# A change to a kernel

A Trainium2 kernel in raw Bass. Each change is traced through the code before it is run; then its result is given, and at the end why.

## The inputs

From the reference program:

~~~python
kernel_name = 'mk_adaln_d2_jaxref_r8_e98f23'
~~~

The reference program's inputs, by name, type and shape:

~~~text
L0_attn_x: float32 [8, 256, 128]
L0_attn_w_q: float32 [128, 1024]
L0_attn_w_kv: float32 [128, 1024]
L0_attn_w_proj: float32 [64, 1]
L0_attn_ln_local_g: float32 [64]
L0_attn_ln_local_b: float32 [64]
L0_attn_ln_global_g: float32 [64]
L0_attn_ln_global_b: float32 [64]
L0_attn_w_out: float32 [1024, 128]
L0_attn_b_out: float32 [128]
L0_ffn_gate_w: float32 [4, 128, 2730]
L0_ffn_gate_b: float32 [4, 2730]
L0_ffn_up_w: float32 [4, 128, 2730]
L0_ffn_up_b: float32 [4, 2730]
L0_ffn_down_w: float32 [4, 2730, 128]
L0_ffn_down_b: float32 [4, 128]
L0_ffn_router_w: float32 [128, 4]
L0_c: float32 [8, 128]
L0_wmod: float32 [128, 768]
L1_attn_Wq: float32 [128, 128]
L1_attn_bq: float32 [128]
L1_attn_Wk: float32 [128, 128]
L1_attn_bk: float32 [128]
L1_attn_Wv: float32 [128, 128]
L1_attn_bv: float32 [128]
L1_attn_Wo: float32 [128, 128]
L1_attn_bo: float32 [128]
L1_attn_rel_bias: float32 [32, 16]
L1_attn_W1: float32 [128, 128]
L1_attn_b1: float32 [128]
L1_attn_W2: float32 [128, 128]
L1_attn_b2: float32 [128]
L1_ffn_Wg: float32 [128, 16]
L1_ffn_w1: float32 [16, 128, 512]
L1_ffn_w2: float32 [16, 512, 128]
L1_c: float32 [8, 128]
L1_wmod: float32 [128, 768]
~~~

## The kernel

This version passes the check below. Parts that the changes do not touch are left out, as marked.

~~~python
from contextlib import ExitStack
import concourse.bass as bass
from concourse import mybir
import numpy as np
F32 = mybir.dt.float32
F32R = mybir.dt.float32r
BF16 = mybir.dt.bfloat16
U32 = mybir.dt.uint32
I32 = mybir.dt.int32
ALU = mybir.AluOpType
ACT = mybir.ActivationFunctionType
X = mybir.AxisListType.X
P = 128
NB, NT, D = 8, 256, 128
TILES = NT // P
TOK = NB * NT
H0, DH0 = 16, 64
HP = H0 // 2
INNER = H0 * DH0
SEG = 16
NSEG = NT // SEG
# ... lines 22 to 31 left out
KEYS = (NSEG + P, NSEG + 2 * P)
# ... lines 33 to 38 left out
CONST = {}
# ... lines 40 to 45 left out
T_STEPS, R_STEPS, SEG_STEPS, G_STEPS = 13, 7, 4, 3
# ... lines 47 to 80 left out
class Bank:
# ... lines 82 to 84 left out
    def index(self, name, slot):
        early = [x for x, kind in self.order if kind == "E"]
        late = [x for x, kind in self.order if kind == "L"]
# ... lines 88 to 98 left out
    def wait_full(self, eng, name, slot):
        eng.wait_ge(self.full, self.index(name, slot) + 1)
# ... lines 101 to 110 left out
    for slot in range(6, NB + 1):
# ... lines 112 to 116 left out
def prob_at(t, e):
    return 2 * t * KEYS[0] + e * KEYS[t]
# ... lines 119 to 122 left out
def layer0_attention(nc, io, keep):
    with ExitStack() as ctx:
        def sb(name, shape, dt=F32):
            return ctx.enter_context(nc.sbuf_tensor(name, shape, dt))
        def sem(name):
            return ctx.enter_context(nc.semaphore(name))
# ... lines 129 to 132 left out
        ident = cst("ident")
# ... lines 134 to 160 left out
        V = sb("V", [P, 2, TILES, INNER])
        wmod = V[:].rearrange("p a t c -> p (a t c)")[:, 0:12 * D].rearrange("p (l n) -> p l n", l=2)
# ... lines 163 to 171 left out
        gc = sb("gc", [P, 4, DH0])
        gsq = sb("gsq", [P, 4, DH0])
        gst = sb("gst", [P, 3, 4])
        gk = sb("gk", [P, 4, DH0])
        gv = sb("gv", [32, 2, HP, P])
        kT = sb("kT", [P, 2, HP, KW])
        qt = sb("qt", [P, 2, NT])
        qr = sb("qr", [P, 2, NT])
        negmax = sb("negmax", [P, 2, TILES, 2])
        Z = sb("Z", [P, 2, TILES, 2])
# ... lines 182 to 188 stand in the diff
        bn2 = sb("bn2", [P, TILES, 6])
        mv2 = sb("mv2", [P, TILES, 2])
        rs2 = sb("rs2", [P, TILES])
        h2 = sb("h2", [P, TILES, D])
        h2T = sb("h2T", [P, NT])
# ... lines 194 to 200 left out
        pos = sb("pos", [P, TILES, E0])
        hp_ = sb("hotpos", [P, 2, TILES, E0])
        slotf = sb("slotf", [P, 2, TILES])
        ew = sb("ew", [P, 3, TILES])
# ... lines 205 to 211 left out
        O = ctx.enter_context(nc.psum_tensor("O", [P, 512], F32))
# ... lines 213 to 215 left out
        cast = sem("cast"); half_set = sem("half_set"); gv_zero = sem("gv_zero");
        pt_zero = sem("pt_zero"); seen_zero = sem("seen_zero"); rl_set = sem("rl_set"); zero_set = sem("zero_set")
# ... lines 218 to 220 left out
        x_in = sem("x_in"); modb_in = (sem("modb_in0"), sem("modb_in1")); wq_in = sem("wq_in")
# ... lines 222 to 226 left out
        lg_mul = sem("lg_mul"); lg_red = sem("lg_red"); seg_step = sem("seg_step"); seg_exp = sem("seg_exp")
        wk_done = sem("wk_done")
        g_step = sem("g_step"); g_sq = sem("g_sq"); g_norm = sem("g_norm")
        gv_in = sem("gv_in")
# ... lines 231 to 242 stand in the diff
            for name, _ in b.order:
                where[name] = (b, t)
        n_w, n_wq, n_small = 5, 4, 2
        block = ctx.enter_context(nc.Block())
        @block.sync
        def _(sp):
# ... lines 249 to 263 left out
            sp.dma_start(wq[:, 0], io["w_q"]).then_inc(wq_in, 16)
            w_halves = io["w_q"].rearrange("p (h s d) -> p h s d", s=2, d=DH0 // 2)
            q_halves = wq[:, 1].rearrange("p (h s d) -> p h s d", s=2, d=DH0 // 2)
            for s in range(2):
                sp.dma_start(q_halves[:, :, s], w_halves[:, :, 1 - s]).then_inc(wq_in, 16)
            sp.dma_start(wout[:], io["w_out"].rearrange("(c p) n -> p c n", p=P)).then_inc(wq_in, 16)
# ... lines 270 to 274 left out
            for e in range(E0):
                sp.dma_start(io["list0"][e * TOK:(e + 1) * TOK].rearrange("(p a r) d -> p a (r d)", p=P, r=2), zero[:, None, :].broadcast_to([P, TOK // P // 2, 256])).then_inc(filled, 16)
            sp.dma_start(io["list1"][0:TOK].rearrange("(p a r) d -> p a (r d)", p=P, r=2), zero[:, None, :].broadcast_to([P, TOK // P // 2, 256])).then_inc(filled, 16)
            sp.wait_ge(gv_zero, 1)
            def pooled_values(b, bp):
                sp.wait_ge(g_norm, 3 * (b + 1))
                if not known_zero(b - 1):
                    sp.wait_ge(o_mm, HP * (b - 1))
# ... lines 283 to 296 left out
        def _(pe):
# ... lines 298 to 320 left out
            def kv_mm(slot, b, bp, t, n):
                if t == 0 and n == 0:
                    bank1.wait_emptied(pe, "hT", slot)
                bank, a = use(f"kv{t}{n}", slot)
                pe.matmul(a[:], hT[:, bp, t * P:(t + 1) * P], wkv[:, n * 512:(n + 1) * 512],
                          start=True, stop=True).then_inc(bank.full, 1)
# ... lines 327 to 353 left out
            def kT_mm(slot, b, bp, c):
                if c == 0:
                    pe.wait_ge(kv_norm, 6 * (b + 1))
                bank, a = use(f"kT{c}", slot)
                for u in range(2):
                    for k in range(TILES):
                        mm = pe.transpose(a[:, u * NT + k * P:u * NT + (k + 1) * P],
                                          V[:, bp, k, (2 * c + u) * P:(2 * c + u + 1) * P], ident)
                mm.then_inc(bank.full, 1)
            def q_proj(n, bp, hp):
                if not known_zero(n):
                    pe.wait_ge(q_rot, n)
                for s in range(2):
                    mm = pe.matmul(Q[:, s * NT:(s + 1) * NT], wq[:, s, hp * P:(hp + 1) * P], hT[:, bp, :],
                                   start=True, stop=True)
                mm.then_inc(q_mm, 1)
            def scores(n, b, bp, hp):
                if hp == 0:
                    bank1.wait_emptied(pe, "kT3", b - 1)
                    bank0.wait_emptied(pe, "gkT", b - 1)
                pe.wait_ge(q_sum, n + 1)
                if not known_zero(n):
                    pe.wait_ge(s_exp, 4 * n)
                for e, at in ((0, 0), (1, SCOLS - P)):
                    pe.matmul(S[:, e, M_AT[e]:SCOLS], identb[:], maskb[:, at:at + SCOLS - M_AT[e]], start=True, stop=False,
                              skip_group_check=True)
                for t, e, to, lo, w in ((1, 0, 0, NSEG, KEYS[1]), (1, 1, 0, 0, KEYS[1]), (0, 0, 0, NSEG, P), (0, 1, 0, 0, KEYS[0]),
                                        (0, 0, P, 0, NSEG)):
                    head = slice(e * DH0, (e + 1) * DH0)
                    mm = pe.matmul(S[:, e, S_AT[t] + to:S_AT[t] + to + w], qr[head, hp % 2, t * P:(t + 1) * P],
                                   kT[head, bp, hp, lo:lo + w], start=False, stop=(t == 0), skip_group_check=True)
# ... lines 385 to 391 stand in the diff
                    for i, (t, kt) in enumerate(((0, 0), (1, 0), (1, 1))):
                        at = prob_at(t, e) + (0 if e == 0 else NSEG) + kt * P
                        pe.transpose(PT[:, e, i * P:(i + 1) * P], prob[:, pb, at:at + P], ident)
                    at = prob_at(e, 1) - NSEG
                    mm = pe.transpose(PT[0:2 * NSEG, e, 3 * P:4 * P], prob[:, pb, at:at + 2 * NSEG], ident)
                mm.then_inc(pT_mm, 1)
            def av(n, b, bp, hp):
                pb = hp % 2
                if hp == 0:
                    pe.wait_ge(gv_in, 128 * (b + 1))
# ... lines 402 to 422 stand in the diff
                for t in range(TILES):
                    for hp in range(HP):
                        mm = pe.matmul(a[:, t * P:(t + 1) * P], attT[:, hp, t * P:(t + 1) * P], wout[:, hp, :],
                                       start=(hp == 0), stop=(hp == HP - 1))
                mm.then_inc(bank.full, 1)
            def h2T_mm(slot, b):
                pe.wait_ge(h2_done, b + 1)
                bank, a = use("h2T", slot)
                for t in range(TILES):
                    mm = pe.transpose(a[:, t * P:(t + 1) * P], h2[:, t, :], ident)
                mm.then_inc(bank.full, 1)
            def router_mm(slot, b):
                bank0.wait_emptied(pe, "h2T", slot)
                bank, a = use("router", slot)
                for t in range(TILES):
                    mm = pe.matmul(a[:, t * E0:(t + 1) * E0], h2T[:, t * P:(t + 1) * P], rw[:], start=True, stop=True)
                mm.then_inc(bank.full, 1)
            def pos_mm(slot, b):
                pe.wait_ge(t_step, T_STEPS * b + 9)
                bank, a = use("pos", slot)
                for t in range(TILES):
                    pe.matmul(a[:, t * E0:(t + 1) * E0], cst("before"), both[:, t, :], start=True, stop=False)
                    mm = pe.matmul(a[:, t * E0:(t + 1) * E0], cst("ones"), seen[:, t, :], start=False, stop=True)
                mm.then_inc(bank.full, 1)
            def slot_program(slot, bp):
                heads, early, late, _ = parts(slot)
                np_ = 1 - bp
                for hp in range(HP):
                    n = slot * HP + hp
                    if hp == 0 and early:
                        hT_mm(slot, slot + 1)
# ... lines 454 to 497 stand in the diff
            pe.matmul(Q[:, 0:E0], cst("ones"), seen[:, TILES, :], start=True, stop=True).then_inc(count_mm, 1)
        @block.scalar
        def _(act):
# ... lines 501 to 503 left out
            act.copy(relt[:], Q[0:H1, :]).then_inc(rel_out, 1)
            def exponentials(n, hp):
                act.wait_ge(s_max, n + 1)
                for t in (1, 0):
                    for e in range(2):
                        act.activation(prob[:, hp % 2, prob_at(t, e):prob_at(t, e) + KEYS[t]],
                                       S[:, e, S_AT[t]:S_AT[t] + KEYS[t]], ACT.Exp,
                                       bias=negmax[:, hp % 2, t, e:e + 1],
                                       accum_out=Z[:, hp % 2, t, e:e + 1]).then_inc(s_exp, 1)
            def slot_program(slot, bp):
                heads, early, late, _ = parts(slot)
                np_ = 1 - bp
                b, l = slot + 1, slot - 1
                for hp in range(HP):
                    n = slot * HP + hp
                    if early and hp == 0:
                        bank1.wait_full(act, "hT", slot)
                        if not known_zero(b - 1):
# ... lines 522 to 527 stand in the diff
                        if not (isinstance(m, int) and m < 2):
# ... lines 529 to 545 stand in the diff
                            bank.wait_full(act, f"kv{t}{k}", slot)
                            if k == 0 and not known_zero(b):
                                act.wait_ge(kv_r, 2 * b + t - 1)
                            act.copy(kvraw[:, t, k * 512:(k + 1) * 512], a[:]).then_inc(bank.drained, 1)
                    if early and hp in (2, 3):
# ... lines 551 to 553 left out
                    if early and hp == 4:
                        bank0.wait_emptied(act, "lgT", slot)
                        act.activation(seg[:, 1, :], seg[:, 0, :], ACT.Exp).then_inc(seg_exp, 1)
                    if late and hp == 4:
                        bank0.wait_full(act, "h2T", slot)
                        if not known_zero(l):
# ... lines 560 to 573 stand in the diff
                                act.wait_ge(s_mm, HP * (b - 1))
                            act.copy(kT[:, np_, 2 * c:2 * c + 2, NSEG:KEYS[1]],
                                     a[:].rearrange("p (u k) -> p u k", u=2)).then_inc(bank.drained, 1)
            over_slots(act, slot_program)
        @block.vector
        def _(dve):
            dve.memset(PT[:], 0.0).then_inc(pt_zero, 1)
            dve.memset(gv[:], 0.0).then_inc(gv_zero, 1)
# ... lines 582 to 595 left out
            for k, (sc, ga) in enumerate(((MCA, MGA), (MCB, MGB))):
# ... lines 597 to 612 left out
            def layernorm1(b):
                if not known_zero(b):
                    dve.wait_ge(ln_step, 6 * b)
                take_waits(dve, taken)
                xr = rows(xt, b)
                for t in range(TILES):
                    i = dve.bn_stats(bn[:, t, :], xr[:, t, :])
                i.then_inc(ln_step, 1)
                dve.wait_ge(ln_step, 6 * b + 1)
                take_waits(dve, taken)
                for t in range(TILES):
                    i = dve.bn_aggr(mv[:, t, :], bn[:, t, :])
                i.then_inc(ln_step, 1)
                dve.wait_ge(ln_step, 6 * b + 2)
                dve.tensor_scalar(rs[:], mv[:, :, 1], EPS, None, ALU.add).then_inc(ln_step, 1)
# ... lines 628 to 639 left out
            def heads_of(a):
                return a.rearrange("p (h d) -> p h d", d=DH0)
# ... lines 642 to 706 left out
            def pooled_norm(slot, b):
                bank0.wait_full(dve, "G", slot)
                if not known_zero(b):
                    dve.wait_ge(g_norm, 3 * b)
                G4 = heads_of(A0[:, 0:256])
                dve.tensor_reduce(gst[:, 0, :], G4, X, ALU.add).then_inc(g_step, 1)
                dve.wait_ge(g_step, G_STEPS * b + 1)
                dve.scalar_tensor_tensor(out=gc[:], in0=gst[:, 0, :, None].broadcast_to([P, 4, DH0]), scalar=-1.0 / DH0,
                                         in1=G4, op0=ALU.mult, op1=ALU.add).then_inc(bank0.drained, 1)
                dve.wait_ge(g_sq, b + 1)
                dve.tensor_reduce(gst[:, 1, :], gsq[:], X, ALU.add).then_inc(g_step, 1)
                dve.wait_ge(g_step, G_STEPS * b + 2)
                dve.tensor_scalar(gst[:, 2, :], gst[:, 1, :], 1.0 / DH0, EPS, ALU.mult, ALU.add).then_inc(g_step, 1)
            def pooled_keys(slot, b, bp):
                bank0.wait_full(dve, "gkT", slot)
                if not known_zero(b - 1):
                    dve.wait_ge(s_mm, HP * (b - 1))
# ... lines 724 to 727 left out
                i.then_inc(bank0.drained, 1)
            def residual(slot, b):
                bank0.wait_full(dve, "out", slot)
                if not known_zero(b):
                    dve.wait_ge(r_step, R_STEPS * b)
                dve.tensor_tensor(res[:], A0[:, 0:NT].rearrange("p (t d) -> p t d", t=TILES),
                                  bout[:, None, :].broadcast_to([P, TILES, D]), ALU.add).then_inc(bank0.drained, 1)
                bank0.wait_emptied(dve, "out", slot)
# ... lines 736 to 750 left out
            def mlp_rows(slot, b):
                dve.wait_ge(ln2_rstd, b + 1)
                if not known_zero(b):
                    dve.wait_ge(scat, 64 * b)
                    bank0.wait_emptied(dve, "h2T", slot - 1)
                for t in range(TILES):
                    i = dve.tensor_scalar(h2[:, t, :], rows(x1, b)[:, t, :], mv2[:, t, 0:1], rs2[:, t:t + 1],
                                          ALU.subtract, ALU.mult)
                i.then_inc(r_step, 1)
                dve.wait_ge(r_step, R_STEPS * b + 6)
                dve.tensor_tensor(h2[:], h2[:], mods(b, MCB), ALU.mult).then_inc(r_step, 1)
                dve.wait_ge(r_step, R_STEPS * b + 7)
                dve.tensor_tensor(h2[:], h2[:], mods(b, MSB), ALU.add).then_inc(h2_done, 1)
            def choose(slot, b):
                T = T_STEPS * b
                bank1.wait_full(dve, "router", slot)
                if known_zero(b):
                    dve.wait_ge(rl_set, 1)
                    dve.wait_ge(seen_zero, 1)
                else:
                    dve.wait_ge(t_step, T)
                dve.tensor_copy(rl[:, :, 0:E0], A1[:, 0:TILES * E0].rearrange("p (t e) -> p t e", t=TILES))\
                    .then_inc(bank1.drained, 1)
                bank1.wait_emptied(dve, "router", slot)
                dve.wait_ge(rl_set, 1)
                take_waits(dve, taken)
                for t in range(TILES):
                    i = dve.max(top[:, t, :], rl[:, t, :])
                i.then_inc(t_step, 1)
                dve.wait_ge(t_step, T + 1)
# ... lines 781 to 784 left out
                i.then_inc(t_step, 1)
                dve.wait_ge(t_step, T + 2)
                dve.tensor_copy(topf[:], topi[:, :, 0:2]).then_inc(t_step, 1)
                dve.tensor_tensor(ew[:, 0, :], top[:, :, 1], top[:, :, 0], ALU.subtract).then_inc(t_step, 1)
                dve.wait_ge(t_step, T + 3)
                for k in range(2):
                    i = dve.tensor_tensor(hot[:, k], cst("iota")[:, None, 0:E0].broadcast_to([P, TILES, E0]),
                                          topf[:, :, k:k + 1].broadcast_to([P, TILES, E0]), ALU.is_equal)
                i.then_inc(t_step, 1)
                dve.wait_ge(t_step, T + 5)
                dve.tensor_tensor(both[:], hot[:, 0], hot[:, 1], ALU.add).then_inc(t_step, 1)
                dve.tensor_copy(seen[:, 0, :], seen[:, TILES, :]).then_inc(t_step, 1)
                dve.wait_ge(t_step, T + 7)
                dve.tensor_tensor(seen[:, 1, :], seen[:, TILES, :], both[:, 0, :], ALU.add).then_inc(t_step, 1)
                dve.wait_ge(t_step, T + 8)
                dve.tensor_tensor(seen[:, 2, :], seen[:, 1, :], both[:, 1, :], ALU.add).then_inc(t_step, 1)
            def list_places(slot, b):
                T = T_STEPS * b
                bank0.wait_full(dve, "pos", slot)
                dve.scalar_tensor_tensor(out=pos[:], in0=cst("iota")[:, None, 0:E0].broadcast_to([P, TILES, E0]),
                                         scalar=float(TOK), in1=A0[:, 0:TILES * E0].rearrange("p (t e) -> p t e", t=TILES),
                                         op0=ALU.mult, op1=ALU.add).then_inc(bank0.drained, 1)
                bank0.wait_emptied(dve, "pos", slot)
                for k in range(2):
                    i = dve.tensor_tensor(hp_[:, k], hot[:, k], pos[:], ALU.mult)
                i.then_inc(t_step, 1)
                dve.wait_ge(t_step, T + 10)
                dve.tensor_reduce(slotf[:], hp_[:], X, ALU.add).then_inc(t_step, 1)
                dve.wait_ge(t_exp, b + 1)
                dve.tensor_scalar(ew[:, 2, :], ew[:, 1, :], 1.0, None, ALU.add).then_inc(t_step, 1)
                dve.wait_ge(t_step, T + 12)
                dve.reciprocal(mixw[:, bass.ds(b * TILES, TILES), 0:1], ew[:, 2, :, None]).then_inc(t_step, 1)
                dve.wait_ge(t_step, T + 13)
# ... lines 818 to 821 left out
                dve.tensor_tensor(mixw[:, bass.ds(b * TILES, TILES), 1:2], mixw[:, bass.ds(b * TILES, TILES), 0:1],
                                  ew[:, 1, :, None], ALU.mult).then_inc(slot_out, 1)
            def slot_program(slot, bp):
                heads, early, late, norm = parts(slot)
                np_ = 1 - bp
                b, l = slot + 1, slot - 1
                for hp in range(HP):
                    n = slot * HP + hp
                    last = heads if hp > 0 else late
# ... lines 831 to 889 stand in the diff
                    dve.wait_ge(q_sum, n)
                dve.tensor_tensor(qt[:].rearrange("p s q -> p (s q)"), Q[:], cst("rotq"), ALU.mult).then_inc(q_rot, 1)
                dve.wait_ge(q_rot, n + 1)
                if not (isinstance(n, int) and n < 2):
                    dve.wait_ge(s_mm, n - 1)
                dve.tensor_tensor(qr[:, buf, :], qt[:, 0, :], qt[:, 1, :], ALU.add).then_inc(q_sum, 1)
            dve.wait_ge(const_in, 16)
            dve.tensor_copy(identb[:], ident).then_inc(cast, 1)
            dve.tensor_copy(maskb[:], cst("mask")).then_inc(cast, 1)
            dve.wait_ge(x_in, 16)
            layernorm1(0)
# ... lines 901 to 918 left out
        def _(pool):
# ... lines 920 to 922 left out
            def heads_of(a):
                return a.rearrange("p (h d) -> p h d", d=DH0)
            def per_head(a):
                return a[:, None, :].broadcast_to([P, H0, DH0])
            def swap_rotate(slot, b, t):
                bank0.wait_emptied(pool, f"kv{t}0", slot)
# ... lines 929 to 937 left out
            def logit_products(b, t):
# ... lines 939 to 941 left out
                pool.tensor_tensor(heads_of(wk[:, t, :]), heads_of(kvr[:, t, :]), per_head(wproj[:]), ALU.mult).then_inc(lg_mul, 1)
            def normalise(b, bp):
                pool.wait_ge(kv_ss, 3 * (b + 1))
                pool.tensor_tensor(krs[:].rearrange("p t h -> p (t h)"), krs[:].rearrange("p t h -> p (t h)"),
                                   half[:],
                                   ALU.pow).then_inc(kv_rstd, 1)
                pool.wait_ge(kv_rstd, b + 1)
                if not known_zero(b - 1):
                    pool.wait_ge(o_mm, HP * (b - 1))
                for t in range(TILES):
                    pool.tensor_tensor(heads_of(V[:, bp, t, :]), heads_of(kvc[:, t, :]),
                                       krs[:, t, :, None].broadcast_to([P, H0, DH0]), ALU.mult).then_inc(kv_norm, 1)
                for t in range(TILES):
                    pool.wait_ge(kv_norm, 6 * b + 1 + t)
                    pool.tensor_tensor(heads_of(V[:, bp, t, :]), heads_of(V[:, bp, t, :]), per_head(lng[:, 0, :]),
                                       ALU.mult).then_inc(kv_norm, 1)
                if not known_zero(b):
                    for t in range(TILES):
                        pool.wait_ge(kv_norm, 6 * b + 3 + t)
                        pool.tensor_tensor(heads_of(V[:, bp, t, :]), heads_of(V[:, bp, t, :]), per_head(lng[:, 1, :]),
                                           ALU.add).then_inc(kv_norm, 1)
            def weigh(slot, b):
                bank1.wait_emptied(pool, "pkT", slot)
                for t in range(TILES):
                    pool.wait_ge(lg_red, 2 * b + t + 1)
                    pool.tensor_tensor(heads_of(wk[:, t, :]), heads_of(kvr[:, t, :]),
                                       pk[:, t, :, None].broadcast_to([P, H0, DH0]), ALU.mult).then_inc(wk_done, 1)
            def normalise_pooled(slot, b):
                pool.wait_ge(g_step, G_STEPS * (b + 1))
                pool.tensor_tensor(gst[:, 2, :], gst[:, 2, :], half[:, 0:4], ALU.pow).then_inc(g_rstd, 1)
                pool.wait_ge(g_rstd, b + 1)
                if not known_zero(b):
                    pool.wait_ge(gv_in, 128 * b)
                    bank0.wait_emptied(pool, "gkT", slot - 1)
                pool.tensor_tensor(gk[:], gc[:], gst[:, 2, :, None].broadcast_to([P, 4, DH0]), ALU.mult).then_inc(g_norm, 1)
                for k, op in ((2, ALU.mult), (3, ALU.add)):
                    pool.wait_ge(g_norm, 3 * b + k - 1)
                    pool.tensor_tensor(gk[:], gk[:], lng[:, k, None, :].broadcast_to([P, 4, DH0]), op).then_inc(g_norm, 1)
            def slot_program(slot, bp):
                heads, early, late, norm = parts(slot)
                np_ = 1 - bp
                b, l = slot + 1, slot - 1
                for hp in range(HP):
                    n = slot * HP + hp
                    if early and hp in (1, 2):
                        swap_rotate(slot, b, hp - 1)
                        logit_products(b, hp - 1)
# ... lines 989 to 1002 stand in the diff
                        for k in range(2):
# ... lines 1004 to 1011 stand in the diff
            pool.wait_ge(scat, 64 * NB)
def expert_tiles(eng, ntiles, tile):
    for e in range(E0):
# ... lines 1015 to 1021 left out
def layer0_experts(nc, io, keep):
    LAG, BUFS = 3, 4
    with ExitStack() as ctx:
        def sb(name, shape, dt=F32):
            return ctx.enter_context(nc.sbuf_tensor(name, shape, dt))
        def ps(name, shape):
            return ctx.enter_context(nc.psum_tensor(name, shape, F32))
        def sem(name):
            return ctx.enter_context(nc.semaphore(name))
# ... lines 1031 to 1033 left out
        ident = keep["const"][:, CONST["ident"][0]:CONST["ident"][0] + P]
# ... lines 1035 to 1268 left out
    def wait_full(self, eng, name, slot):
        eng.wait_ge(self.full, self.index(name, slot) + 1)
# ... lines 1271 to 1273 left out
    for slot in range(-1, LOOP_FROM):
# ... lines 1275 to 1278 left out
    for slot in range(LOOP_FROM + 4, NB + 2):
# ... lines 1280 to 1286 left out
def layer1_attention(nc, io, keep):
    with ExitStack() as ctx:
        def sb(name, shape, dt=F32):
            return ctx.enter_context(nc.sbuf_tensor(name, shape, dt))
        def ps(name, shape):
            return ctx.enter_context(nc.psum_tensor(name, shape, F32))
        def sem(name):
            return ctx.enter_context(nc.semaphore(name))
# ... lines 1295 to 1297 left out
        ident, x1 = cst("ident"), keep["x1"]
# ... lines 1299 to 1320 left out
        V = sb("V_1", [P, 2, 2, D])
        negmax = sb("negmax1", [P, 2, 2])
        Z = sb("Z_1", [P, 4, 2])
        rZ = sb("rZ_1", [P, 4, 2])
        prob = sb("prob1", [P, 4, 2, NT])
        pT = sb("pT_1", [P, 2, 4 * P])
        att = sb("att1", [P, 2, D])
        attT = sb("attT1", [P, NT])
# ... lines 1329 to 1337 left out
        h2T = sb("h2T_1", [P, NT])
# ... lines 1339 to 1352 left out
        O = [ps(f"O_1{k}", [P, 512]) for k in range(2)]
# ... lines 1354 to 1361 left out
        pT_mm = sem("pT_mm"); recip = sem("recip"); p_done = sem("p_done"); pT_out = sem("pT_out"); B_mm = sem("B_mm"); B_out = sem("B_out"); o_mm = sem("o_mm")
# ... lines 1363 to 1372 left out
        def _(sp):
# ... lines 1374 to 1383 left out
            def slot_program(slot, bp):
                heads, E, A, Bp = phases(slot)
# ... lines 1386 to 1415 left out
        def _(pe):
# ... lines 1417 to 1445 left out
            def av(n, slot, b, bp, u):
                pair, qb = u // 2, u % 2
                pe.wait_ge(pT_out, n + 1)
                if u == 0:
                    bankE.wait_emptied(pe, "vT", slot - 1)
                    if not known_zero(b - 1):
                        pe.wait_ge(dA, NA * (b - 2) + 1)
                for e in range(2):
                    hh = 2 * pair + e
                    to = qb * D + hh * DH1
                    for kb in range(2):
                        mm = pe.matmul(O[bp][:, to:to + DH1], pT[:, u % 2, (2 * e + kb) * P:(2 * e + kb + 1) * P],
                                       V[:, bp, kb, hh * DH1:(hh + 1) * DH1], start=(kb == 0), stop=(kb == 1), skip_group_check=True)
                mm.then_inc(o_mm, 1)
# ... lines 1460 to 1474 left out
            def slot_program(slot, bp):
                heads, E, A, Bp = phases(slot)
# ... lines 1477 to 1529 left out
        def _(act):
# ... lines 1531 to 1533 left out
            def slot_program(slot, bp):
                heads, E, A, Bp = phases(slot)
                np_ = 1 - bp
# ... lines 1537 to 1608 left out
        def _(pool):
# ... lines 1610 to 1620 left out
            def slot_program(slot, bp):
                heads, E, A, Bp = phases(slot)
                np_ = 1 - bp
# ... lines 1624 to 1665 left out
        def _(dve):
# ... lines 1667 to 1870 left out
            def steps(slot, lp, half):
                _, E, A, Bp = phases(slot)
# ... lines 1873 to 1884 left out
            def slot_program(slot, bp):
                heads, E, A, Bp = phases(slot)
# ... lines 1887 to 1911 left out
def layer1_experts(nc, io, keep):
    CH = HID1 // P
    with ExitStack() as ctx:
        def sb(name, shape, dt=F32):
            return ctx.enter_context(nc.sbuf_tensor(name, shape, dt))
        def ps(name, shape):
            return ctx.enter_context(nc.psum_tensor(name, shape, F32))
        def sem(name):
            return ctx.enter_context(nc.semaphore(name))
        ident = keep["const"][:, CONST["ident"][0]:CONST["ident"][0] + P]
# ... lines 1922 to 1930 left out
        PART = 2 * TILES
# ... lines 1932 to 1967 left out
        def _(pe):
            def transpose(e, k, g):
                pe.wait_ge(rows_in[k], 16 * (g + 1))
                wait_round(pe, xT_out, e, 2)
                pe.transpose(XT[k % 2][:, 0:P], rows[:, k], ident).then_inc(xT_mm, 1)
            def expert(e, k, g):
                last = isinstance(e, int) and e == E1
# ... lines 1975 to 2013 left out
        def _(dve):
# ... lines 2015 to 2026 left out
            for k in range(PARTS):
                part = slice(k * PART, (k + 1) * PART)
# ... lines 2029 to 2085 left out
def build(nc, io):
    with ExitStack() as ctx:
        def sb(name, shape, dt=F32):
            return ctx.enter_context(nc.sbuf_tensor(name, shape, dt))
# ... lines 2090 to 2110 left out
~~~

## The check

Each version is built for the chip and then run in the instruction-level simulator with its race detector on. The run must end, and the outputs must be finite and agree with the reference within bounds. A version can fail by a data race, a semaphore race, a deadlock, NaN or inf, wrong values, a read of memory that it has not written, or a refusal by the build. The simulator fills memory that was never written with NaN and refuses most reads of bytes that still belong to an earlier tile. The race detector takes semaphore waits and drains, with what follows from them, as order. Queue order serves between TensorE's matmuls and transposes, except in the row-tile case below; on another engine it does not order a compute instruction's write after an earlier compute instruction's read, whatever the distance. It also counts as data races, when nothing orders them, two engines on one PSUM bank and 32-partition quadrant, reads included; two matmuls from different row tiles of one tiling mode into one bank and quadrant; and two Pool instructions in which different Q7 cores both read or both write the same 16 partitions, the cores being counted from each operand's start partition. A wait on an engine's compute instruction covers its earlier compute instructions. Most reads of SBUF or PSUM bytes last written under another tensor's name are refused, padding included.

## Change 1, to the kernel above

~~~diff
--- before.py
+++ after.py
@@ -182,7 +182,6 @@
         rZ = sb("rZ", [P, 2, TILES, 2])
         prob = sb("prob", [P, 2, 2 * SCOLS])
         pT = sb("pT", [P, 2, 2, 512])
-        att = sb("att", [P, 2, TILES, P])
         attT = sb("attT", [P, HP, NT])
         res = sb("res", [P, TILES, D])
         x1 = keep["x1"]
@@ -231,12 +230,11 @@
         q_mm = sem("q_mm"); q_rot = sem("q_rot"); q_sum = sem("q_sum")
         s_mm = sem("s_mm"); s_max = sem("s_max"); s_exp = sem("s_exp")
         pT_mm = sem("pT_mm"); pT_out = sem("pT_out")
-        o_mm = sem("o_mm"); o_recip = sem("o_recip"); o_norm = sem("o_norm")
-        aT_mm = sem("aT_mm"); aT_out = sem("aT_out")
+        z_recip = sem("z_recip"); p_norm = sem("p_norm"); o_mm = sem("o_mm"); aT_out = sem("aT_out")
         r_step = sem("r_step"); ln2_rstd = sem("ln2_rstd"); h2_done = sem("h2_done")
         t_step = sem("t_step"); t_exp = sem("t_exp"); slot_out = sem("slot_out"); kv_rstd = sem("kv_rstd"); g_rstd = sem("g_rstd")
         scat = sem("scat"); count_mm = sem("count_mm"); count_out = sem("count_out")
-        bank0 = Bank(sem("a0_full"), sem("a0_drained"), "kv00:E out:L kv10:E lgT:E h2T:L pos:L G:E kT2:E gkT:E")
+        bank0 = Bank(sem("a0_full"), sem("a0_drained"), "kv00:E kv10:E out:L lgT:E h2T:L G:E pos:L kT2:E gkT:E")
         bank1 = Bank(sem("a1_full"), sem("a1_drained"), "hT:E kv01:E kv11:E pkT:E router:L kT0:E kT1:E kT3:E")
         where = {}
         for b, t in ((bank0, A0), (bank1, A1)):
@@ -385,7 +383,7 @@
                 mm.then_inc(s_mm, 1)
             def pT_tr(n, hp):
                 pb = hp % 2
-                pe.wait_ge(s_exp, 4 * (n + 1))
+                pe.wait_ge(p_norm, n + 1)
                 if not known_zero(n):
                     pe.wait_ge(pT_out, n)
                 for e in range(2):
@@ -402,21 +400,13 @@
                 pe.wait_ge(pT_out, n + 1)
                 if not known_zero(n):
                     pe.wait_ge(aT_out, n)
-                blocks = ((0,), (1, 2))
-                for t in range(TILES):
-                    pe.matmul(O[:, t * P:(t + 1) * P], pT[0:32, pb, t, 3 * P:4 * P], gv[:, bp, hp, :],
-                              start=True, stop=False, skip_group_check=True)
+                pe.matmul(O[:, 0:NT], gv[:, bp, hp, :], pT[0:32, pb, :, 3 * P:4 * P], start=True, stop=False, skip_group_check=True)
+                for kt, first, keys in ((0, 0, 0), (1, P, 2 * P)):
                     for e in range(2):
-                        for kt, i in enumerate(blocks[t]):
-                            mm = pe.matmul(O[:, t * P + e * DH0:t * P + (e + 1) * DH0], pT[:, pb, e, i * P:(i + 1) * P],
-                                           V[:, bp, kt, (2 * hp + e) * DH0:(2 * hp + e + 1) * DH0],
-                                           start=False, stop=(kt == t), skip_group_check=True)
+                        head = (2 * hp + e) * DH0
+                        mm = pe.matmul(O[e * DH0:(e + 1) * DH0, first:NT], V[:, bp, kt, head:head + DH0],
+                                       pT[:, pb, e, keys:keys + NT - first], start=False, stop=(kt == 1), skip_group_check=True)
                 mm.then_inc(o_mm, 1)
-            def aT_tr(n, hp):
-                pe.wait_ge(o_norm, n + 1)
-                for t in range(TILES):
-                    mm = pe.transpose(O[:, NT + t * P:NT + (t + 1) * P], att[:, hp % 2, t, :], ident)
-                mm.then_inc(aT_mm, 1)
             def out_mm(slot, b):
                 pe.wait_ge(aT_out, 8 * (b + 1))
                 bank, a = use("out", slot)
@@ -454,44 +444,42 @@
                     last = heads if hp > 0 else late
                     if heads:
                         scores(n, slot, bp, hp)
+                    if isinstance(slot, int) and slot == -1 and hp == HP - 1:
+                        pe.wait_ge(wq_in, 16 * n_wq)
+                        pe.wait_ge(cast, 2)
+                        pe.wait_ge(pt_zero, 1)
+                    if hp < HP - 1 and heads:
+                        q_proj(n + 1, bp, hp + 1)
+                    if hp == HP - 1 and early:
+                        q_proj(n + 1, np_, 0)
+                    if late and hp == 2:
+                        out_mm(slot, slot - 1)
+                    if early and hp == 7:
+                        for c in (2, 3):
+                            kT_mm(slot, slot + 1, np_, c)
+                    if (late if hp < 2 else heads):
+                        av(n - 2, slot if hp > 1 else slot - 1, bp if hp > 1 else np_, (hp - 2) % HP)
                     if last:
                         pT_tr(n - 1, (hp - 1) % HP)
-                    if (late if hp < 2 else heads):
-                        aT_tr(n - 2, (hp - 2) % HP)
-                    if heads and hp < HP - 1:
-                        q_proj(n + 1, bp, hp + 1)
-                    if last:
-                        av(n - 1, slot if hp > 0 else slot - 1, bp if hp > 0 else np_, (hp - 1) % HP)
-                    if early and hp == 0:
+                    if early and hp in (0, 1):
                         for k in range(2):
-                            kv_mm(slot, slot + 1, np_, 0, k)
-                    if late and hp == 1:
-                        out_mm(slot, slot - 1)
-                    if early and hp == 1:
-                        for k in range(2):
-                            kv_mm(slot, slot + 1, np_, 1, k)
+                            kv_mm(slot, slot + 1, np_, hp, k)
                     if early and hp == 4:
                         lgT_mm(slot, slot + 1)
+                    if late and hp == 4:
+                        h2T_mm(slot, slot - 1)
                     if early and hp == 5:
                         pkT_mm(slot, slot + 1)
-                    if late and hp == 4:
-                        h2T_mm(slot, slot - 1)
-                    if late and hp == 5:
+                    if late and hp == 6:
                         router_mm(slot, slot - 1)
-                    if late and hp == 6:
-                        pos_mm(slot, slot - 1)
                     if early and hp == 6:
                         kT_mm(slot, slot + 1, np_, 0)
                         G_mm(slot, slot + 1)
+                        kT_mm(slot, slot + 1, np_, 1)
+                    if late and hp == 7:
+                        pos_mm(slot, slot - 1)
                     if early and hp == 7:
-                        for c in range(1, 4):
-                            kT_mm(slot, slot + 1, np_, c)
                         gkT_mm(slot, slot + 1)
-                        if isinstance(slot, int) and slot == -1:
-                            pe.wait_ge(wq_in, 16 * n_wq)
-                            pe.wait_ge(cast, 2)
-                            pe.wait_ge(pt_zero, 1)
-                        q_proj(n + 1, np_, 0)
             over_slots(pe, slot_program)
             pe.wait_ge(t_step, T_STEPS * NB)
             pe.wait_ge(q_rot, NB * HP)
@@ -522,6 +510,17 @@
                             act.wait_ge(q_mm, HP * (b - 1))
                         act.copy(hT[:, np_, :], A1[:, 0:NT]).then_inc(bank1.drained, 1)
                     last = heads if hp > 0 else late
+                    if heads:
+                        if not (isinstance(n, int) and n < 2):
+                            act.wait_ge(pT_mm, n - 1)
+                            act.wait_ge(z_recip, n - 1)
+                        exponentials(n, hp)
+                    if (late if hp < 2 else heads):
+                        m = n - 2
+                        act.wait_ge(o_mm, m + 1)
+                        if late and hp == 2:
+                            bank0.wait_full(act, "out", slot)
+                        act.copy(attT[:, (hp - 2) % HP, :], O[:, 0:NT]).then_inc(aT_out, 1)
                     if last:
                         m, pb = n - 1, (hp - 1) % 2
                         act.wait_ge(pT_mm, m + 1)
@@ -529,17 +528,6 @@
                             act.wait_ge(o_mm, m - 1)
                         act.copy(pT[:, pb, 0, :], PT[:, 0, :])
                         act.copy(pT[:, pb, 1, :], PT[:, 1, :]).then_inc(pT_out, 1)
-                    if (late if hp < 2 else heads):
-                        m = n - 2
-                        act.wait_ge(aT_mm, m + 1)
-                        if late and hp == 2:
-                            bank0.wait_full(act, "out", slot)
-                        act.copy(attT[:, (hp - 2) % HP, :], O[:, NT:2 * NT]).then_inc(aT_out, 1)
-                    if heads:
-                        if not (isinstance(n, int) and n < 2):
-                            act.wait_ge(pT_mm, n - 1)
-                            act.wait_ge(o_recip, n - 1)
-                        exponentials(n, hp)
                     if early and hp in (0, 1):
                         t = hp
                         for k, (bank, a) in enumerate(((bank0, A0), (bank1, A1))):
@@ -560,14 +548,14 @@
                             bank1_router_read = T_STEPS * (l - 1) + 1
                             act.wait_ge(t_step, bank1_router_read)
                         act.copy(h2T[:], A0[:, 0:NT]).then_inc(bank0.drained, 1)
-                    if late and hp == 6:
-                        act.wait_ge(t_step, T_STEPS * l + 4)
-                        act.activation(ew[:, 1, :], ew[:, 0, :], ACT.Exp).then_inc(t_exp, 1)
                     if early and hp == 6:
                         bank0.wait_emptied(act, "G", slot)
                         act.activation(gsq[:], gc[:], ACT.Square).then_inc(g_sq, 1)
+                    if late and hp == 7:
+                        act.wait_ge(t_step, T_STEPS * l + 4)
+                        act.activation(ew[:, 1, :], ew[:, 0, :], ACT.Exp).then_inc(t_exp, 1)
                     if early and hp in (6, 7):
-                        for c in ((0,) if hp == 6 else (1, 2, 3)):
+                        for c in ((0, 1) if hp == 6 else (2, 3)):
                             bank, a = where[f"kT{c}"]
                             bank.wait_full(act, f"kT{c}", slot)
                             if c == 0 and not known_zero(b - 1):
@@ -831,59 +819,54 @@
                     m, pb = n - 1, (hp - 1) % 2
                     if early and hp == 5:
                         segment_weights(b)
+                    if last:
+                        dve.wait_ge(s_exp, 4 * (m + 1))
+                        if not (isinstance(m, int) and m < 2):
+                            dve.wait_ge(p_norm, m - 1)
+                        dve.reciprocal(rZ[:, pb], Z[:, pb]).then_inc(z_recip, 1)
+                        dve.wait_ge(z_recip, m + 1)
+                        for t in (1, 0):
+                            for e in range(2):
+                                part = prob[:, pb, prob_at(t, e):prob_at(t, e) + KEYS[t]]
+                                i = dve.tensor_scalar(part, part, rZ[:, pb, t, e:e + 1], None, ALU.mult)
+                        i.then_inc(p_norm, 1)
                     if heads:
-                        if not (isinstance(n, int) and n < 2):
-                            dve.wait_ge(s_exp, 4 * (n - 1))
                         dve.wait_ge(s_mm, n + 1)
                         for t in (1, 0):
                             i = dve.tensor_reduce(negmax[:, hp % 2, t, :], S[:, :, S_AT[t]:S_AT[t] + KEYS[t]], X, ALU.max, negate=True)
                         i.then_inc(s_max, 1)
-                    if last:
-                        dve.wait_ge(s_exp, 4 * (m + 1))
-                        if not (isinstance(m, int) and m < 2):
-                            dve.wait_ge(o_norm, m - 1)
-                        dve.reciprocal(rZ[:, pb], Z[:, pb]).then_inc(o_recip, 1)
-                    if (heads and hp < HP - 1):
+                    if (heads if hp < HP - 1 else early):
                         rotate_queries(n + 1, (hp + 1) % 2)
-                    if last:
-                        dve.wait_ge(o_mm, m + 1)
-                        dve.wait_ge(o_recip, m + 1)
-                        if not (isinstance(m, int) and m < 2):
-                            dve.wait_ge(aT_mm, m - 1)
-                        dve.tensor_tensor(heads_of(att[:, pb].rearrange("p t c -> p (t c)")), heads_of(O[:, 0:NT]),
-                                          rZ[:, pb].rearrange("p t e -> p (t e)")[:, :, None].broadcast_to([P, 4, DH0]),
-                                          ALU.mult).then_inc(o_norm, 1)
                     if early and hp in (1, 2):
                         kv_rotate(slot, b, hp - 1)
                         kv_center(b, hp - 1)
-                    if norm and hp == 2:
-                        layernorm1(slot + 2)
+                    if late and hp == 2:
+                        residual(slot, l)
                     if early and hp == 3:
                         logits(b)
                         kv_variance(b)
-                    if late and hp == 1:
-                        residual(slot, l)
                     if late and hp == 3:
                         mlp_rows(slot, l)
                     if early and hp == 4:
                         segment_softmax(slot, b)
+                    if norm and hp == 4:
+                        layernorm1(slot + 2)
                     if early and hp == 5:
                         weights_back(slot, b)
                     if early and hp == 5 and known_zero(b):
                         first_row_share(slot, np_)
-                    if late and hp == 5:
-                        choose(slot, l)
-                    if late and hp == 6:
-                        list_places(slot, l)
-                    if early and hp == 6:
-                        pooled_norm(slot, b)
-                    if norm and hp == 6:
+                    if norm and hp == 5:
                         if isinstance(slot, int) and slot == -1:
                             dve.wait_ge(modb_in[1], 16)
                         layernorm1_end(slot + 2)
+                    if early and hp == 6:
+                        pooled_norm(slot, b)
+                    if late and hp == 6:
+                        choose(slot, l)
+                    if late and hp == 7:
+                        list_places(slot, l)
                     if early and hp == 7:
                         pooled_keys(slot, b, np_)
-                        rotate_queries(n + 1, 0)
             def rotate_queries(n, buf):
                 dve.wait_ge(q_mm, n + 1)
                 if not known_zero(n):
@@ -989,14 +972,16 @@
                     if late and hp == 2:
                         pool.wait_ge(r_step, R_STEPS * l + 5)
                         pool.tensor_tensor(rs2[:], rs2[:], half[:, 0:TILES], ALU.pow).then_inc(ln2_rstd, 1)
-                    if norm and hp == 3:
+                    if early and hp == 3:
+                        normalise(b, np_)
+                    if norm and hp == 4:
                         pool.wait_ge(ln_step, 6 * (slot + 2) + 3)
                         pool.tensor_tensor(rs[:], rs[:], half[:, 0:TILES], ALU.pow).then_inc(ln_rstd, 1)
-                    if early and hp == 3:
-                        normalise(b, np_)
                     if early and hp == 5 and not known_zero(b):
                         weigh(slot, b)
-                    if late and hp == 6:
+                    if early and hp == 6:
+                        normalise_pooled(slot, b)
+                    if late and hp == 7:
                         pool.wait_ge(slot_out, 2 * (l + 1))
                         pool.wait_ge(filled, 16 * (E0 + 1))
                         take_waits(pool, taken)
@@ -1004,8 +989,6 @@
                             for t in range(TILES):
                                 pool.indirect_dma_start(io["list0"], bass.IndirectOffsetOnAxis(ap=slot_now[:, k, t:t + 1], axis=0),
                                                         h2[:, t, :], None).then_inc(scat, 16)
-                    if early and hp == 6:
-                        normalise_pooled(slot, b)
             pool.wait_ge(ln_step, 3)
             pool.tensor_tensor(rs[:], rs[:], half[:, 0:TILES], ALU.pow).then_inc(ln_rstd, 1)
             over_slots(pool, slot_program)
~~~

### Trace

1. Hunks in order.
 - `att` is removed (SBUF).
 - `o_recip`, `o_norm` and `aT_mm` go; `z_recip` and `p_norm` come. The bank0 order becomes `kv00 kv10 out lgT h2T G pos kT2 gkT`; bank1 is unchanged.
 - `pT_tr` waits on `p_norm`.
 - `av` writes O transposed, 256 columns; `aT_tr` is removed.
 - The PE slot program is reordered: `q_proj`, `out_mm` and `kT_mm` 2,3 move before `av`; `router_mm` moves to hp 6, `kT_mm` 1 to hp 6, `pos_mm` to hp 7.
 - ACT: `exponentials` comes first, then the attT copy from `O[:, 0:NT]`, then the pT copy; the router Exp is at hp 7; kT copies split (0,1) and (2,3).
 - DVE: normalises `prob` in place; `residual` at hp 2, `layernorm1` at 4 and 5, `choose` at 6 after `pooled_norm`, `list_places` at 7.
 - Pool: `normalise`, the ln_rstd pow, `normalise_pooled` and the scatters are moved.

2. Is the new `av` arithmetic right? The first matmul has lhsT `gv[:, bp, hp, :]` [32,128] and rhs `pT[0:32, pb, :, 3 * P:4 * P]`, 2 x 128 = 256 columns, into `O[:, 0:NT]`. In `pT_tr`, block 3 of index e comes from `prob_at(e, 1) - NSEG`, so that index is the query tile and the columns are queries 0..255. Key block 0 uses `keys` 0 and width 256: PT blocks 0 and 1, which are (t0,kt0) and (t1,kt0). Key block 1 uses `first` 128, `keys` 256, width 128: block 2, (t1,kt1). Output rows are 64 per head at partitions 0 and 64. The Trainium skill states that a matmul computes `lhsT.T @ rhs`, so O holds channel by query, as attT needs. The first matmul covers all 128 partitions and 256 columns with `start=True`, so every later one accumulates.

3. Do query columns 0..127 lack a `stop`? Their last writer is kt 0 with `stop` false. The PSUM page of the Trainium skill says that `last_mm` has no observable effect, and `skip_group_check=True` stands on each matmul. Nothing is lost.

4. Is `prob` ordered? For head m, DVE waits `s_exp` 4(m+1), forms rZ, waits `z_recip` m+1, scales four parts of 144, 144, 272 and 272 columns (832 in all), and increments `p_norm`. PE waits `p_norm` n+1 before transposing. ACT rewrites the buffer for head n only after `pT_mm` n-1 and `z_recip` n-1; `pT_mm` n-1 itself follows `p_norm` n-1. Old rZ readers are covered by `p_norm` m-1. These accesses have waits.

5. The wait `s_exp, 4 * (n - 1)` before negmax is removed. Does ACT still read negmax two heads back? The new `last` block runs first and waits `s_exp` 4n, a higher value. For n=0 nothing has read; for n=1 it waits 4; for n=8, in slot 1, `last` is `late`, and it waits 32. That closes it.

6. O and attT. `av` waits `aT_out` n, ACT waits `o_mm` m+1. In slot 1, `out_mm` at hp 2 waits `aT_out` 8; the eighth copy is ACT's at hp 1, fed by `av` at PE hp 1. ACT at hp 2 waits for `out` full before overwriting attT index 0. Ordered, no cycle.

7. Bank order against PE order, slot 1 (first with heads, early b=2 and late l=0).
 - Bank0 on PE: hp 0 kv00, hp 1 kv10, hp 2 out, hp 4 lgT then h2T, hp 6 G. These agree with the list.
 - At hp 7 the PE text issues `for c in (2, 3): kT_mm(...)` before `av`, and `pos_mm` only after `pT_tr`. The list places pos at position 6 and kT2 at position 7.
 - `wait_full` waits for `index + 1`, so ACT's copy of kT2 needs eight fills of this slot, while kT2 is issued as the seventh. The body of `use` is left out; it is the only guard that `kT_mm` has for reusing A0. Taken in list order it asks that pos be drained before kT2. Pos is drained by DVE in `list_places` after `wait_full(dve, "pos", slot)`, and `pos_mm` stands behind kT2 on the same PE queue.
 PE waits for pos to be emptied; pos cannot be filled until PE moves on. This is a circular wait.

8. Does bank1 agree? PE: hp 0 hT, kv01; hp 1 kv11; hp 5 pkT; hp 6 router, kT0, kT1; hp 7 kT3. The list gives `hT kv01 kv11 pkT router kT0 kT1 kT3`, the same order. The counts match, but the consumers matter too. At hp 6 PE issues `router_mm`, then `kT_mm(..., 0)`, then `G_mm`. kT0 reuses A1, so it needs router drained, which DVE does inside `choose`. DVE at hp 6 runs `pooled_norm` first, with `bank0.wait_full(dve, "G", slot)`, and only then `choose`. G is issued by PE after kT0. So kT0 waits on `choose`, `choose` stands behind `pooled_norm`, `pooled_norm` waits on G, and G stands behind kT0. This cycle comes one head earlier than step 7's.

9. Could some other path drain router? The printed drain is `dve.tensor_copy(rl[:, :, 0:E0], ...)` with `then_inc(bank1.drained, 1)` in `choose`, called at `late and hp == 6`. ACT's router Exp at hp 7 reads `ew`, not the bank. Nothing else printed drains router.

10. Do slots -1 and 0 reach slot 1? They have early work without late work, so router and pos do not appear: kT0 follows pkT, and kT2 follows G. `q_proj` at slot -1, hp 7 has its `wq_in`, `cast` and `pt_zero` waits directly above it, and DVE's `rotate_queries(n + 1, ...)` there matches. These slots proceed.

11. Weighing. No data race shows in the rewritten attention arithmetic. The circular wait at slot 1, hp 6 between PE and DVE holds on every schedule because both queues issue in order; behind it, the pos and kT2 order at hp 7 makes a second. The one reliance is that the unprinted `use` waits for the preceding bank user to be drained. The forecast is that the run stops with PE at kT0 and DVE at G.

Verdict before the run: it deadlocks (chance of passing: 4 in 100).

### Result

The version deadlocked.

~~~text
DeadlockException: Deadlock detected!
simulate(): machine quiescent with 15 timeline(s) still parked — deadlock:
  Core 0: DVE waits for PE, PE waits for ACT, ACT waits for DVE.
  The program has branches, so an instruction said to be still to come may never run.
  Core 0: DVE is stuck at I-3862 (EventSemaphore, just before kernel.py:700): a0_full (Sem166) is 17 and must be >= 18. PE I-770 (Matmult, kernel.py:343) would add 1, but comes 12 instructions after I-757, where PE is stuck; 36 more instructions would add to it.
  Core 0: PE is stuck at I-757 (Matmult, kernel.py:358): a1_drained (Sem169) is 18 and must be >= 19. ACT I-2596 (TensorCopy, kernel.py:563) would add 1, but comes 2 instructions after I-2593, where ACT is stuck; 29 more instructions would add to it.
  Core 0: ACT is stuck at I-2593 (Activation, kernel.py:553): a0_drained (Sem167) is 17 and must be >= 18. DV
~~~

## Trying a fix

Step 8: DVE's `a0_full` 18 is G in slot 1, PE's `a1_drained` 19 is router before kT0; ACT's `a0_drained` 18 awaits G's drain. The text breaks off there. `choose` must precede `pooled_norm`. Step 7's hidden cycle needs kT2 listed before pos.

~~~diff
--- before.py
+++ after.py
@@ -235,5 +235,5 @@
         t_step = sem("t_step"); t_exp = sem("t_exp"); slot_out = sem("slot_out"); kv_rstd = sem("kv_rstd"); g_rstd = sem("g_rstd")
         scat = sem("scat"); count_mm = sem("count_mm"); count_out = sem("count_out")
-        bank0 = Bank(sem("a0_full"), sem("a0_drained"), "kv00:E kv10:E out:L lgT:E h2T:L G:E pos:L kT2:E gkT:E")
+        bank0 = Bank(sem("a0_full"), sem("a0_drained"), "kv00:E kv10:E out:L lgT:E h2T:L G:E kT2:E pos:L gkT:E")
         bank1 = Bank(sem("a1_full"), sem("a1_drained"), "hT:E kv01:E kv11:E pkT:E router:L kT0:E kT1:E kT3:E")
         where = {}
@@ -860,8 +860,8 @@
                             dve.wait_ge(modb_in[1], 16)
                         layernorm1_end(slot + 2)
+                    if late and hp == 6:
+                        choose(slot, l)
                     if early and hp == 6:
                         pooled_norm(slot, b)
-                    if late and hp == 6:
-                        choose(slot, l)
                     if late and hp == 7:
                         list_places(slot, l)
~~~

`choose` needs only router, which PE issues before kT0, so router drains, kT0 passes and G follows. With kT2 listed seventh, its predecessor G is drained at hp 6, and ACT drains kT2 without needing pos. The Bank arithmetic for the new order is left out, likely generic. A race in the moved steps could still show, since slot 1 never finished; the printed waits make that less likely. Chance of passing: 83 in 100.

The patched version passed the check.

The pass confirms that both circular waits are gone; neither hunk was tested alone, and the patched version was not run on a chip. It cures the fault. "must precede" and "needs" are too strong: by the printed order, draining router first, or issuing `G_mm` before kT0, would also break the first cycle, and issuing `pos_mm` before kT2 would break the second. "needs only router" omits `rl_set`, `seen_zero` and `t_step`. The generic Bank arithmetic was a guess. In a slot that has both, ACT's Square and `normalise_pooled` now follow all of `choose`, as they did in the earlier kernel.

## Why change 1 failed

A user of a shared bank waits until the previous user in the list is drained, and each engine takes its queue in order; the body of `use` is left out, but the message shows this wait at kT0. The earlier kernel ran `choose` at hp 5, before `G` was waited for, and issued `pos` before `kT2`, as listed. A chip would hang too: the Trainium skill gives VectorE a strict FIFO, and PE's matmuls keep program order.

The trace in hindsight. The forecast was right, and by the right cause: step 8 decided it, with step 9 finding no other printed drain of `router`. Both hold.

Steps 7 and 8 rested on the left-out body of `use`; the message settles that PE waits on `a1_drained`. It names ACT's kT copy as an instruction that would add to that count, but the copy of kT0 itself waits for kT0 to be filled; by bank1's list the nineteenth drain is router's, after seven in each of slots -1 and 0 and four in slot 1. Step 1 blurs one move: below hp 7 `q_proj` already stood before `av`. The second fault of step 7 was not run by itself, because the stop came one head earlier. The patched version lacks it: `kT2` stands before `pos` in bank0's list, as PE issues them.

To carry over. When work that shares a rotating PSUM bank is reordered, check for each use that the engine draining its predecessor reaches that drain without first waiting, directly or through another engine, on something that the producer issues after that use.
